# A change to a kernel

A Trainium2 kernel in raw Bass. Each change is traced through the code before it is run; then its result is given, and at the end why.

## The inputs

From the reference program:

~~~python
kernel_name = 'mk_sandwich_d1_jaxref_r8_b0f2b5'
~~~

The reference program's inputs, by name, type and shape:

~~~text
L0_attn_x: float32 [8, 256, 256]
L0_attn_Wq: float32 [256, 256]
L0_attn_Wk: float32 [256, 64]
L0_attn_Wv: float32 [256, 64]
L0_attn_Wo: float32 [256, 256]
L0_attn_b_out: float32 [256]
L0_ffn_w_router: float32 [8, 256]
L0_ffn_wg: float32 [8, 640, 256]
L0_ffn_wu: float32 [8, 640, 256]
L0_ffn_wd: float32 [8, 256, 640]
L0_ffn_sg: float32 [2, 640, 256]
L0_ffn_su: float32 [2, 640, 256]
L0_ffn_sd: float32 [2, 256, 640]
~~~

## The kernel

This version passes the check below. Parts that the changes do not touch are left out, as marked.

~~~python
from contextlib import ExitStack
import concourse.bass as bass
from concourse import mybir
F32 = mybir.dt.float32
F32R = mybir.dt.float32r
BF16 = mybir.dt.bfloat16
U32 = mybir.dt.uint32
ALU = mybir.AluOpType
ACT = mybir.ActivationFunctionType
AXX = mybir.AxisListType.X
P = 128
NB = 8
NT = 16
NG = 8
NE = 8
IC = 5
TG = 4
BLK = 256
NK = (2 * NT * P + NE * (BLK - 1)) // BLK
SUB = 2 * NK
DENSE = TG * IC
LAST = DENSE + IC * NK
NC = LAST + DENSE
PIECES = ((0, 2), (2, 4), (4, 5))
EPS = 1e-5
LEAD = 7
START = -18
LAG = 16
EARLY = 55
JOIN = 64
LAST4 = NT - 4
SCALE = 8 ** -0.5
FRONT = [("f_stats", -101), ("f_dev", -97), ("f_norm", -90), ("f_turn", -85), ("f_qkv", -77), ("f_rope", -77),
         ("f_first", -69), ("f_second", -67), ("f_third", -65), ("q0", -53), ("q1", -56), ("k", -49)]
BACK = [("b_turn", 47), ("b_out", 51), ("b_stats", 51), ("b_dev", 51), ("b_norm", 56), ("b_add", 59),
        ("b_stats2", 59), ("b_dev2", 59), ("b_norm2", 66), ("b_turn2", 71), ("b_route", 75)]
ORDER = "2 s0 s1 b s2 c v a m0 t w m1 m2 m3 s3"
PICKS = ((0, 14), (14, 2))
PICK = {4: [(0, k) for k in range(4)], 5: [(0, 4), (0, 5)], 6: [(0, 6), (0, 7)], 7: [(0, 8)],
        8: [(1, k) for k in range(9)]}
CHOOSE = {9: (0, 1, 2), 11: (3, 4, 5, 6, 7, 8, 9), 12: (10, 11, 12), 13: (13, 14, 15), 14: (16, 17), 15: (18, 19),
          17: (20,), 18: (21, 22)}
def sequence(c):
    return 0 if c < DENSE else 1 + (c - DENSE) // IC if c < LAST else NK + 1
def plan():
# ... lines 46 to 50 left out
    def sides(n):
        for b in range(NB):
            for stages, lag in ((FRONT, LAG), (BACK, 16)):
                for what, at in stages:
                    for T in range(2):
                        if n == max(32 * b + at + lag * T, 4 * START):
                            out.append((what, 2 * b + T))
    def step(n):
        firsts = ahead.get(n, [])
        for o in ORDER.split():
            if o == "2" and 0 <= n < 64:
                out.append(("pass2", n))
            if o in "abc":
                out.extend(("pass1", k, "abc".index(o)) for k in firsts)
            if o == "w" and 0 <= n - 2 < 64:
                out.append(("weigh", n - 2))
                if n % 2:
# ... lines 68 to 139 left out
            out.extend(("finish", LAST4 + t) for t in range(4))
    return out
def banks(stages):
    use, count, ring, turn = {}, [0] * 8, (3, 4, 5), 0
    for s in stages:
        if s[0] == "ring":
            ring = s[1]
        elif s[0] in ("f_turn", "f_qkv", "q0", "q1", "k", "pass1", "turn", "back", "b_turn", "b_out", "b_turn2", "b_route"):
            b = ring[turn % len(ring)]
            turn += 1
            count[b] += 1
            use[s] = (b, count[b])
        elif s[0] == "pass2":
            count[0] += 1
            use[s] = (0, count[0])
        elif s[0] == "up" and not DENSE <= s[1] < LAST:
            b = 2 * (s[1] % 2)
            for m in range(2):
                count[b + m] += 1
                use["up", s[1], m] = (b + m, count[b + m])
        elif s[0] == "up":
            b = s[1] % 4
            count[b] += 1
            use[s] = (b, count[b])
        elif s[0] in ("xt", "rank", "token"):
            b = {"rank": 6, "token": 7}.get(s[0], 6 + s[1] % 2)
            count[b] += 1
            use[s] = (b, count[b])
        elif s[0] == "down" and s[1] % IC == 0:
            for b in (4 + sequence(s[1]) % 2,) if DENSE <= s[1] < LAST else (4, 5):
                count[b] += 1
                use["down", s[1], b] = (b, count[b])
    return use
class Waits:
    def __init__(self, eng):
        self.eng, self.known = eng, {}
    def wait_ge(self, sem, value):
        if value > self.known.get(sem, 0):
            self.eng.wait_ge(sem, value)
            self.known[sem] = value
def build(nc, x, wqkv, wo, bout, wr, wsh, wa, wb, wc, rope, cf32, cbf, crf, out):
    ctx = ExitStack()
    with ctx:
        def sem(name):
            return ctx.enter_context(nc.semaphore(name))
        def sb(name, shape, dt, stack=ctx):
            return stack.enter_context(nc.sbuf_tensor(name, shape, dt))
        PS = ctx.enter_context(nc.psum_tensor("PS", [P, 4096], F32))
        def bank(b, lo=0, hi=512):
            return PS[:, 512 * b + lo:512 * b + hi]
        X1 = sb("X1", [P, NT, 256], F32)
        XH = sb("XH", [P, 2, NT * P], F32R)
        XL = sb("XL", [P, 2, NT * P], F32R)
        RAW = sb("RAW", [P, 3840], F32)
        BN = sb("BN", [P, 48, 6], F32)
        MV = sb("MV", [P, 48, 2], F32)
        VE = sb("VE", [P, 48], F32)
        RS = sb("RS", [P, 48], F32)
        mhalf = sb("mhalf", [P, 1], F32)
        CF = sb("CF", [P, 512], F32)
        identf = CF[:, 0:128]
        LT = CF[:, 128:192]
# ... lines 202 to 206 left out
        CR = sb("CR", [P, 256], BF16)
        ES = sb("ES", [P, NT, NE], F32)
        CMB = sb("CMB", [P, NT, NE], F32)
        CTX = sb("CTX", [P, 2, 2, 256], F32)
        CTT = sb("CTT", [P, 2, 256], F32)
        YY = sb("YY", [P, 2, 256], F32)
        BO = sb("BO", [P, 256], F32)
        WO = sb("WO", [P, 2, 256], F32)
        WRF = sb("WRF", [P, 16], F32)
        WRH = sb("WRH", [P, 16], F32R)
        WRL = sb("WRL", [P, 16], F32R)
        att = ExitStack()
        def ab(name, shape, dt):
            return sb(name, shape, dt, att)
        QC = ab("QC", [P, 2, 32, 64], BF16)
        KC = ab("KC", [P, 2, NG, 2, 64], BF16)
        WQ = ab("WQ", [P, 2, 384], F32)
        ROPE = ab("ROPE", [P, 2, 16], F32)
        XN = ab("XN", [P, 2, 256], F32)
        XNT = ab("XNT", [P, 2, 256], F32)
        RQ = ab("RQ", [P, 2, 384], F32)
        RA = ab("RA", [P, 2, 320], F32)
        RB = ab("RB", [P, 2, 320], F32)
        RR = ab("RR", [P, 2, 320], F32)
        RT = ab("RT", [P, 2, 320], F32)
        QT = ab("QT", [P, 3, 16, 256], BF16)
        KAB = ab("KAB", [P, 3, NG, 2, 256], BF16)
        VZ = ab("VZ", [P, 4, 2, 4, 96], F32)
        YC = ab("YC", [P, 2, 256], F32)
        RC = ab("RC", [P, 2, 8], F32)
        NMT = ab("NMT", [48, 2, 256], BF16)
        NM = ab("NM", [P, 2, 2, 16], F32)
        NR = ab("NR", [P, 2, 16], F32)
        NBF = ab("NBF", [P, 2, 48], BF16)
        PF = ab("PF", [P, 3, 1536], F32)
        CB = ab("CB", [P, 2 * 128], BF16)
        ident = CB[:, 0:128]
        maskn = CB[:, 128:256]
        att.close()
        WH = [sb("WH0", [P, 3840], F32R)]
        WL = [sb("WL0", [P, 3840], F32R)]
        SS = sb("SS", [P, 2, 512], F32)
        HF = sb("HF", [P, 2, 512], F32)
        HH = sb("HH", [P, 4, 512], F32R)
        HL = sb("HL", [P, 4, 512], F32R)
        ACC = sb("ACC", [P, NT, 256], F32)
        early = ExitStack()
        RK = sb("RK", [P, 3, 1024], F32, early)
        E46 = sb("E46", [P, 2 * NT, SUB], BF16, early)
        OHV = sb("OHV", [P, 2 * NT, 2, SUB], BF16, early)
        ALO = sb("ALO", [P, 2 * NT, P], BF16, early)
        early.close()
        late = ExitStack()
        YG = sb("YG", [P, NT - 1, 2, 256], F32, late)
# ... lines 261 to 263 left out
        SG = sb("SG", [P, 3, 128], F32)
        SM = sb("SM", [P, 2, 16], F32)
        SELB = sb("SELB", [P, NT, NE], BF16)
        CNT = sb("CNT", [P, 8], F32)
        C64 = sb("C64", [P, 64], F32)
        NBK = sb("NBK", [P, 8], F32)
        BASE = sb("BASE", [P, 8], F32)
        END = sb("END", [P, 8], F32)
        SL = sb("SL", [P, NT, NE], F32)
        EQ = sb("EQ", [P, NT, NE], F32)
        SAB = sb("SAB", [P, 2, NT], F32)
        SUMS = sb("SUMS", [P, NT], F32)
        WAB = sb("WAB", [P, 2, NT], F32)
        SIDX = sb("SIDX", [P, 2 * NT], U32)
        LOU = sb("LOU", [P, 2, 2 * NT], U32)
        LOF = sb("LOF", [P, 2, 2 * NT], F32)
        IDS = sb("IDS", [P, 2 * SUB], F32)
        XIDX = sb("XIDX", [P, SUB], U32)
        GE = sb("GE", [P, NK, NE], F32)
        EB = sb("EB", [P, NK], F32)
        WIDX = sb("WIDX", [P, NK], U32)
        XG = sb("XG", [P, 2, 2, 256], F32)
        XGH = sb("XGH", [P, 2, 512], F32R)
        XGL = sb("XGL", [P, 2, 512], F32R)
        YO = sb("YO", [P, 2, 2, 256], F32)
        XN2 = nc.dram_tensor("xn2", (NT * P, 256), F32, kind="Internal").ap()
        YS = nc.dram_tensor("ys", (SUB * P, 256), F32, kind="Internal").ap()
        full = [sem(f"full{b}") for b in range(8)]
        free = [sem(f"free{b}") for b in range(8)]
# ... lines 293 to 299 left out
        d_yg = [sem(f"d_yg{i}") for i in range(NT)]
        picked = [sem(f"picked{k}") for k in range(2)]
        dn4, l_acc = sem("dn4"), sem("l_acc")
        zero, zpad = sem("zero"), sem("zpad")
        f_st, f_mv, f_ve, f_rs, f_xn = (sem(n) for n in ("f_st", "f_mv", "f_ve", "f_rs", "f_xn"))
        b_st, b_mv, b_ve, b_rs, b_yn, b_x1 = (sem(n) for n in ("b_st", "b_mv", "b_ve", "b_rs", "b_yn", "b_x1"))
        c_st, c_mv, c_ve, c_rs, c_x2, c_xh = (sem(n) for n in ("c_st", "c_mv", "c_ve", "c_rs", "c_x2", "c_xh"))
# ... lines 307 to 309 left out
        k_1, k_2, k_3, k_4, k_5 = (sem(f"k_{k}") for k in range(1, 6))
        v_1 = sem("v_1")
        n_0, n_1, n_2, n_3 = (sem(f"n_{k}") for k in range(4))
        pv, sums, zeroed, ev = (sem(n) for n in ("pv", "sums", "zeroed", "ev"))
        wrs, w_hi, w_lo, h_hi, h_lo, dn, rt, x_hi, ymix = (
            sem(n) for n in ("wrs", "w_hi", "w_lo", "h_hi", "h_lo", "dn", "rt", "x_hi", "ymix"))
        silu, rs_, w_idx = sem("silu"), sem("slots"), sem("w_idx")
        stages = plan()
        use = banks(stages)
        def wide(mask, k):
            return mask.unsqueeze(1).broadcast_to([P, k, 128])
        def parts_of(i):
            T = i % 2
            r = RQ[:, T, :]
            return (T, r, VZ[:, (i // 2) % 4, T, :, :].rearrange("p a (m x) -> p a m x", x=48), r[:, 320:384].rearrange("p (a m d) -> p a m d", m=2, d=8),
                    RR[:, i % 2, :].rearrange("p (h d) -> p h d", d=8),
                    RT[:, i % 2, :].rearrange("p (h d) -> p h d", d=8),
                    QC[:, T, :, :].rearrange("p h (s d) -> p h s d", d=8),
                    KC[:, T, :, :, :].rearrange("p h u (s d) -> p h u s d", d=8)[:, :, 0, :, :])
        def wide_of(c):
            return 256 if DENSE <= c < LAST else 512
        def mixed(e, c):
            if 0 <= c:
                b, k = use["up", c] if wide_of(c) == 256 else use["up", c, 1]
                e.wait_ge(free[b], k)
        def read(e, key):
            if key in use:
                b, k = use[key]
                e.wait_ge(free[b], k)
        def made(e, key):
            if key in use:
                b, k = use[key]
                e.wait_ge(full[b], k)
        block = ctx.enter_context(nc.Block())
        @block.tensor
        def _(eng):
            e = Waits(eng)
            def mm(o, l, r, start, stop=True):
                return eng.matmul(o, l, r, start=start, stop=stop, skip_group_check=True)
            def take(key):
                b, k = use[key]
                e.wait_ge(free[b], k - 1)
                return b
            def half_turn(key, src, idn):
                c = take(key)
                for k in range(2):
                    t = eng.transpose(bank(c, 128 * k, 128 * k + 128), src[:, 128 * k:128 * k + 128], idn)
                t.then_inc(full[c], 1)
            def pass2(n):
                b, g = n // 8, n % 8
                u = b % 3
                for k in range(6):
                    e.wait_ge(d_nm[k], 16 * (n // 4 + 1))
                z = take(("pass2", n))
                for a in range(2):
                    o = bank(z + a).rearrange("p (j t) -> p j t", j=2)
                    mm(o, KAB[:, u, g, a, 0:128], QT[:, u, 2 * g:2 * g + 2, :], True)
                o = bank(z + 2).rearrange("p (a j t) -> p a j t", a=2, j=2)
                for a in range(2):
                    t = mm(o[:, a, :, :], KAB[:, u, g, a, 128:256], QT[:, u, 2 * g:2 * g + 2, 128:256], a == 0)
                t.then_inc(full[z], 1)
            def pass1(n, part):
                b, g = n // 8, n % 8
                u = b % 3
                for T in range(2):
                    read(e, ("q0", 2 * b + T))
                    read(e, ("q1", 2 * b + T))
                    read(e, ("k", 2 * b + T))
                c = take(("pass1", n, part))
                if part == 0:
                    mm(bank(c).rearrange("p (a t) -> p a t", a=4), ident, wide(maskn, 4), True, False)
                    for j in range(2):
                        t = mm(bank(c, 256 * j, 256 * j + 256), QT[:, u, 2 * g + j, 0:128],
                               KAB[:, u, g, :, 0:128], False)
                else:
                    j = part - 1
                    o = bank(c).rearrange("p (a t) -> p a t", a=2)
                    mm(o[:, :, 128:256], ident, wide(maskn, 2), True, False)
                    t = mm(bank(c), QT[:, u, 2 * g + j, 128:256],
                           KAB[:, u, g, :, :].rearrange("p a t -> p (a t)"), False)
                t.then_inc(full[c], 1)
            def weigh(n):
                b, g = n // 8, n % 8
                h, m = n // 2, n % 2
                e.wait_ge(zeroed, 2 * n + 2)
                e.wait_ge(v_1, 2 * b + 2)
                if m == 0:
                    e.wait_ge(ev, h - 1)
                for kb in range(2):
                    for r in range(4):
                        j, a = r // 2, r % 2
                        at = 1024 + 256 * a + 128 * j if kb else 512 * a + 256 * j
                        n_q = 128 if kb else 256
                        o = PS[32 * r:32 * r + 32, 512 * (6 + h % 2) + 128 * kb:512 * (6 + h % 2) + 256]
                        t = mm(o, VZ[:, b % 4, kb, g // 2, 32 * m:32 * m + 32], PF[:, n % 3, at:at + n_q],
                               m + kb == 0, m == 1 and kb == 1)
                t.then_inc(pv, 1)
            def spread(key, ready, src):
                i = key[1]
                e.wait_ge(ready, i + 1)
                e.wait_ge(d_cb, 16)
                c = take(key)
                o = bank(c).bitcast(BF16)
                for n in range(8):
                    t = eng.transpose(o[:, 128 * n:128 * n + 128], src(n), ident)
                t.then_inc(full[c], 1)
            def up(c):
                q, ic = sequence(c), c % IC
                hi, lo = WH[q % 2], WL[q % 2]
                if c < 2:
                    e.wait_ge(free[0], use["pass2", 63][1])
                e.wait_ge(w_lo, IC * q + ic + 1)
                block = DENSE <= c < LAST
                if block:
# ... lines 424 to 466 left out
            def ranks():
                e.wait_ge(picked[0], 9)
                e.wait_ge(picked[1], 9)
                e.wait_ge(d_cr, 16)
                c = take(("rank", 0))
                mm(bank(c, 0, 128), CR[:, 0:128], SELB[:, :, :], True)
                for t in range(NT - 1):
                    mm(bank(c, 8 * t + 8, 128).rearrange("p (t e) -> p t e", e=8), CR[:, 128:256],
                       SELB[:, t, :].unsqueeze(1).broadcast_to([P, NT - 1 - t, NE]), False)
                for t in range(NT):
                    m = mm(bank(c, 128, 136), CR[:, 128:256], SELB[:, t, :], False)
                m.then_inc(full[c], 1)
            def tokens():
                e.wait_ge(rt, 20)
                c = take(("token", 0))
                for j in range(2 * NT):
                    m = mm(bank(c, 0, 2 * SUB), ALO[:, j, :], OHV[:, j, :, :].rearrange("p v s -> p (v s)"), j == 0, j == 2 * NT - 1)
                m.then_inc(full[c], 1)
            def turn_block(k):
                e.wait_ge(d_xg[k % 2], 32 * (k // 2 + 1))
                c = take(("xt", k))
                for q in range(2):
                    for h in range(2):
                        at = 256 * h + 128 * q
                        t = eng.transpose(bank(c, at, at + 128), XG[:, k % 2, q, 128 * h:128 * h + 128], identf)
                t.then_inc(full[c], 1)
            for s in stages:
# ... lines 494 to 498 left out
                elif what == "f_qkv":
# ... lines 500 to 502 left out
                    for k in range(2):
                        t = mm(bank(c, 0, 384), XNT[:, i % 2, 128 * k:128 * k + 128], WQ[:, k, :], k == 0, k == 1)
                    t.then_inc(full[c], 1)
                elif what in ("q0", "q1"):
                    m = int(what[1])
                    spread(s, q_4, lambda n: QC[:, i % 2, 16 * m + 2 * n:16 * m + 2 * n + 2, :].rearrange("p h d -> p (h d)"))
                elif what == "k":
                    spread(s, k_5, lambda n: KC[:, i % 2, n, :, :].rearrange("p u d -> p (u d)"))
                elif what == "pass1":
                    pass1(i, s[2])
                elif what == "turn":
                    e.wait_ge(n_3, i + 1)
                    c = take(s)
                    o = bank(c, 0, 128).bitcast(BF16)
                    for T in range(2):
                        t = eng.transpose(o[0:48, 128 * T:128 * T + 128], NBF[:, T, :], ident)
                    t.then_inc(full[c], 1)
                elif what == "pass2":
                    pass2(i)
                elif what == "weigh":
                    weigh(i)
                elif what == "back":
                    e.wait_ge(ev, i + 1)
                    half_turn(s, YC[:, i % 2, :], identf)
                elif what == "b_turn":
# ... lines 528 to 563 left out
        def _(eng):
# ... lines 565 to 567 left out
            def copy(o, i):
                return eng.activation(o, i, ACT.Copy)
            for s in stages:
# ... lines 571 to 573 left out
                if what == "f_turn":
                    made(e, s)
                    made(e, ("f_qkv", i - 2))
                    copy(XNT[:, i % 2, :], bank(c, 0, 256)).then_inc(free[c], 1)
                elif what == "f_qkv":
                    made(e, s)
                    e.wait_ge(r_a, i - 1)
                    e.wait_ge(v_1, i - 1)
                    copy(RQ[:, i % 2, :], bank(c, 0, 384)).then_inc(free[c], 1)
                elif what in ("q0", "q1"):
                    b, T, m = i // 2, i % 2, int(what[1])
                    made(e, s)
                    made(e, ("pass2", 8 * (b - 2) - 1))
                    copy(QT[:, b % 3, 8 * m:8 * m + 8, 128 * T:128 * T + 128],
                         bank(c).bitcast(BF16).rearrange("p (n t) -> p n t", t=128)).then_inc(free[c], 1)
                elif what == "k":
                    b, T = i // 2, i % 2
                    kv = bank(c).bitcast(BF16).rearrange("p (n t) -> p n t", t=128)
                    made(e, s)
                    made(e, ("pass2", 8 * (b - 2) - 1))
                    e.wait_ge(zpad, 2 * (b % 3) + 2)
                    copy(KAB[0:64, b % 3, :, 0, 128 * T:128 * T + 128], kv[0:64])
                    copy(KAB[64:128, b % 3, :, 1, 128 * T:128 * T + 128], kv[64:128]).then_inc(free[c], 1)
                elif what == "turn":
                    made(e, s)
                    for r in range(6):
                        e.wait_ge(d_nm[r], 16 * (i - 1))
                    copy(NMT[:, i % 2, :], bank(c, 0, 128).bitcast(BF16)[0:48, :]).then_inc(free[c], 1)
                elif what == "pass2":
                    made(e, s)
                    e.wait_ge(pv, i - 2)
                    eng.activation(PF[:, i % 3, :], PS[:, 512 * c:512 * c + 1536], ACT.Exp, scale=SCALE).then_inc(free[c], 1)
                elif what == "weigh" and i % 2:
                    h = i // 2
                    e.wait_ge(pv, i + 1)
                    made(e, ("back", h - 2))
                    copy(YC[:, h % 2, :], bank(6 + h % 2, 0, 256)).then_inc(ev, 1)
                elif what == "b_turn":
                    made(e, s)
                    made(e, ("b_out", i - 2))
                    copy(CTT[:, i % 2, :], bank(c, 0, 256)).then_inc(free[c], 1)
                elif what == "b_turn2":
                    made(e, s)
                    copy(XH[:, :, 128 * i:128 * i + 128],
                         bank(c, 0, 256).rearrange("p (k t) -> p k t", k=2)).then_inc(c_xh, 1)
                elif what == "b_route":
                    made(e, s)
                    copy(ES[:, i, :], bank(c, 0, 8)).then_inc(free[c], 1)
                elif what == "split":
                    q, m = s[1], s[2]
# ... lines 624 to 668 left out
        def _(eng):
            e = Waits(eng)
            def normed(o, src, i):
                return eng.tensor_scalar(o, src, MV[:, i, 0:1], RS[:, i:i + 1], ALU.subtract, ALU.mult)
            def rope_part(i):
                T, r, vb, v, R, Rt, Q, K = parts_of(i)
                qk = r[:, 0:320].rearrange("p (h d) -> p h d", d=8)
                C = ROPE[:, T, 0:8].unsqueeze(1).broadcast_to([P, 40, 8])
                S = ROPE[:, T, 8:16].unsqueeze(1).broadcast_to([P, 40, 8])
                rb = RB[:, T, :].rearrange("p (h d) -> p h d", d=8)
                read(e, ("f_qkv", i))
                e.wait_ge(d_rp, 16)
                eng.tensor_tensor(RA[:, T, :].rearrange("p (h d) -> p h d", d=8), qk, C, ALU.mult)
                eng.tensor_tensor(rb[:, :, 0:4], qk[:, :, 4:8], S[:, :, 0:4], ALU.mult)
                eng.tensor_tensor(rb[:, :, 4:8], qk[:, :, 0:4], S[:, :, 4:8], ALU.mult).then_inc(r_a, 1)
            def first(i):
                T, r, vb, v, R, Rt, Q, K = parts_of(i)
                e.wait_ge(r_a, i + 1)
                eng.tensor_tensor(RR[:, T, :], RA[:, T, :], RB[:, T, :], ALU.add).then_inc(r_r, 1)
                e.wait_ge(r_r, i + 1)
                e.wait_ge(zero, 5)
                made(e, ("q0", i - 2))
                made(e, ("q1", i - 2))
                eng.tensor_copy(Q[:, :, 0:3, :], R[:, 0:32, :].unsqueeze(2).broadcast_to([P, 32, 3, 8])).then_inc(q_1, 1)
            def second(i):
                T, r, vb, v, R, Rt, Q, K = parts_of(i)
                made(e, ("k", i - 2))
                eng.tensor_copy(K[:, :, 0:4:3, :], R[:, 32:40, :].unsqueeze(2).broadcast_to([P, 8, 2, 8]))
                eng.tensor_copy(K[:, :, 5, :], R[:, 32:40, :]).then_inc(k_1, 1)
                e.wait_ge(q_1, i + 1)
                eng.tensor_tensor(Rt[:, 0:32, :], R[:, 0:32, :], Q[:, :, 0, :], ALU.subtract).then_inc(q_2, 1)
                e.wait_ge(k_1, i + 1)
                eng.tensor_tensor(Rt[:, 32:40, :], R[:, 32:40, :], K[:, :, 0, :], ALU.subtract).then_inc(k_2, 1)
            def third(i):
                T, r, vb, v, R, Rt, Q, K = parts_of(i)
                e.wait_ge(q_2, i + 1)
                eng.tensor_copy(Q[:, :, 3:5, :], Rt[:, 0:32, :].unsqueeze(2).broadcast_to([P, 32, 2, 8])).then_inc(q_3, 1)
                e.wait_ge(k_2, i + 1)
                eng.tensor_copy(K[:, :, 1:5:3, :], Rt[:, 32:40, :].unsqueeze(2).broadcast_to([P, 8, 2, 8])).then_inc(k_3, 1)
                e.wait_ge(q_3, i + 1)
                eng.tensor_tensor(Q[:, :, 5, :], Rt[:, 0:32, :], Q[:, :, 3, :], ALU.subtract).then_inc(q_4, 1)
                e.wait_ge(k_3, i + 1)
                eng.tensor_tensor(K[:, :, 2, :], Rt[:, 32:40, :], K[:, :, 1, :], ALU.subtract).then_inc(k_4, 1)
                e.wait_ge(k_4, i + 1)
                eng.tensor_copy(KC[:, T, :, 1, :], KC[:, T, :, 0, :]).then_inc(k_5, 1)
            def pass1(n, part):
                h, q = n // 4 % 2, n % 4
                c = use["pass1", n, part][0]
                made(e, ("pass1", n, part))
                e.wait_ge(n_1, n // 4 - 1)
                if part == 0:
                    o, i = NM[:, h, 0, 4 * q:4 * q + 4], bank(c).rearrange("p (h t) -> p h t", t=128)
                else:
                    at = 4 * q + 2 * (part - 1)
                    o, i = NM[:, h, 1, at:at + 2], bank(c).rearrange("p (a t) -> p a t", a=2)
                eng.tensor_reduce(o, i, AXX, ALU.max, negate=True).then_inc(free[c], 1)
            def neg(m, part):
                src = NM[:, m % 2, :, :].rearrange("p t (i a) -> p t a i", a=2)
                nb = NBF[:, :, :].rearrange("p t (a s i) -> p t a s i", a=2, s=3)
                nr = NR[:, :, :].rearrange("p t (a i) -> p t a i", a=2)
                if part == 0:
                    for k in range(4):
                        for a in range(3):
                            read(e, ("pass1", 4 * m + k, a))
                    made(e, ("turn", m - 1))
                    eng.tensor_copy(nb[:, :, :, 0, :], src).then_inc(n_0, 1)
                elif part == 1:
                    e.wait_ge(n_0, m + 1)
                    eng.tensor_tensor(nr, src, nb[:, :, :, 0, :], ALU.subtract).then_inc(n_1, 1)
                elif part == 2:
                    e.wait_ge(n_1, m + 1)
                    eng.tensor_copy(nb[:, :, :, 1, :], nr).then_inc(n_2, 1)
                else:
                    e.wait_ge(n_2, m + 1)
                    eng.tensor_tensor(nb[:, :, :, 2, :], nr, nb[:, :, :, 1, :], ALU.subtract).then_inc(n_3, 1)
            def divide(k):
                b, a = k // 4, k % 4
                c = use["back", k][0]
                src = bank(c, 0, 256).rearrange("p (t h x) -> p t h x", t=2, x=16)
                made(e, ("back", k))
                read(e, ("back", k - 1))
                eng.reciprocal(RC[:, :, :], src[:, :, :, 8]).then_inc(sums, 1)
                made(e, ("b_turn", 2 * b - 3))
                e.wait_ge(sums, k + 1)
                eng.tensor_tensor(CTX[:, b % 2, :, 64 * a:64 * a + 64].rearrange("p t (h d) -> p t h d", d=8), src[:, :, :, 0:8],
                                  RC[:, :, :].unsqueeze(3).broadcast_to([P, 2, 8, 8]), ALU.mult).then_inc(free[c], 1)
# ... lines 755 to 870 left out
            def up(c):
                n = wide_of(c)
                b, k = use["up", c] if n == 256 else use["up", c, 1]
                if n == 256:
                    e.wait_ge(silu, c - DENSE + 1)
                else:
                    read(e, ("up", c, 0))
                e.wait_ge(full[b], k)
                e.wait_ge(h_hi, c - 1)
                e.wait_ge(h_lo, c - 1)
                eng.tensor_tensor(HF[:, c % 2, 0:n], SS[:, c % 2, 0:n], bank(b, 512 - n, 512) if n == 256 else bank(b),
                                  ALU.mult).then_inc(free[b], 1)
# ... lines 883 to 896 left out
            def mix(i):
                tg, q = i // 4, i % 4
                b, k = use["down", IC * tg, 4 + q // 2]
                e.wait_ge(free[b], k)
                e.wait_ge(rt, 23)
                e.wait_ge(d_yg[i], 32)
                for k in range(2):
                    e.wait_ge(ymix, 2 * i + k)
                    eng.scalar_tensor_tensor(out=ACC[:, i, :], in0=YG[:, i % (NT - 1), k, :], scalar=WAB[:, k, i:i + 1], in1=ACC[:, i, :],
                                             op0=ALU.mult, op1=ALU.add).then_inc(ymix, 1)
            for s in stages:
# ... lines 908 to 914 left out
                elif what == "f_norm":
                    e.wait_ge(f_rs, i + 1)
                    made(e, ("f_turn", i - 2))
                    normed(XN[:, i % 2, :], X1[:, i, :], i).then_inc(f_xn, 1)
# ... lines 919 to 923 left out
                    second(i)
                elif what == "f_third":
                    third(i)
                elif what == "pass1":
                    pass1(i, s[2])
                elif what == "neg":
                    neg(i, s[2])
                elif what == "back":
                    divide(i)
                elif what == "b_out":
# ... lines 934 to 937 left out
                    e.wait_ge(d_xn[i % 2], 16 * (i // 2))
                    eng.tensor_tensor(YY[:, i % 2, :], bank(c, 0, 256), BO[:, :], ALU.add).then_inc(free[c], 1)
                elif what == "b_stats":
                    read(e, ("b_out", i))
# ... lines 942 to 1022 left out
        def _(eng):
# ... lines 1024 to 1033 left out
            def deviation(i, ve, rs, k):
                eng.tensor_scalar(VE[:, i:i + 1], MV[:, i, 1:2], EPS, None, ALU.add, ALU.bypass).then_inc(ve, 1)
                e.wait_ge(ve, k + 1)
                eng.tensor_tensor(RS[:, i:i + 1], VE[:, i:i + 1], mhalf[:, :], ALU.pow).then_inc(rs, 1)
            def weights(q, k):
                lo, hi = PIECES[k]
                e.wait_ge(w_idx, 1)
                e.wait_ge(w_lo, IC * (q - 1) + hi)
                eng.indirect_dma_start(RAW[:, 768 * lo:768 * hi], None, (wa, wb, wc)[k],
                                       bass.IndirectOffsetOnAxis(ap=WIDX[:, q - 1:q], axis=0)).then_inc(d_raw[k], 16)
            def block_rows(k):
                e.wait_ge(rt, 21)
                for t in range(2):
                    e.wait_ge(d_xn[t], 16 * NT // 2)
                if k >= 2:
                    made(e, ("xt", k - 2))
                for q in range(2):
                    eng.indirect_dma_start(XG[:, k % 2, q, :], None, XN2,
                                           bass.IndirectOffsetOnAxis(ap=XIDX[:, 2 * k + q:2 * k + q + 1], axis=0)).then_inc(d_xg[k % 2], 16)
            def results(i):
                e.wait_ge(d_ys[0], 16 * ((NK + 1) // 2))
                e.wait_ge(d_ys[1], 16 * (NK // 2))
                e.wait_ge(dn, LAST)
                if i == NT - 1:
                    e.wait_ge(ymix, 2)
                for k in range(2):
                    eng.indirect_dma_start(YG[:, i % (NT - 1), k, :], None, YS,
                                           bass.IndirectOffsetOnAxis(ap=SIDX[:, NT * k + i:NT * k + i + 1], axis=0)).then_inc(d_yg[i], 16)
            def causal(n):
                read(e, ("pass2", n))
                for o in (PF[:, n % 3, 0:1024].rearrange("p (h t) -> p h t", t=256)[:, :, 0:128],
                          PF[:, n % 3, 1024:1536].rearrange("p (h t) -> p h t", t=128)):
                    eng.affine_select(out=o, in_=o, pattern=[[0, 4], [1, 128]], base=0, channel_multiplier=-1,
                                      compare_op=ALU.is_ge, fill=0.0).then_inc(zeroed, 1)
            for s in stages:
                what, i = s[0], s[1]
                if what == "pass2":
                    causal(i)
                elif what == "f_dev":
                    e.wait_ge(f_mv, i + 1)
                    deviation(i, f_ve, f_rs, i)
                    if i in (1, 3, 5):
                        z = KAB[:, i // 2, :, :, :].bitcast(F32)
                        e.wait_ge(f_rs, i + 1)
                        eng.memset(z[64:128, :, 0, :], 0.0).then_inc(zpad, 1)
                        e.wait_ge(zpad, i)
                        eng.memset(z[0:64, :, 1, :], 0.0).then_inc(zpad, 1)
                        e.wait_ge(zpad, i + 1)
                elif what == "f_rope":
                    T, r, vb, v, R, Rt, Q, K = parts_of(i)
                    read(e, ("f_qkv", i))
                    e.wait_ge(pv, 8 * (i // 2 - 3))
                    eng.tensor_copy(vb[:, :, :, 0:8], v).then_inc(v_1, 1)
                elif what == "b_dev":
# ... lines 1088 to 1116 left out
            def load_x(b):
                eng.dma_start(X1[:, 2 * b:2 * b + 2, :],
                              x[256 * b:256 * b + 256, :].rearrange("(t p) d -> p t d", p=P)).then_inc(d_x[b], 16)
# ... lines 1120 to 1128 left out
            def shared(j, q):
                for k, (lo, hi) in enumerate(PIECES):
                    if q:
                        e.wait_ge(w_lo, IC * (q - 1) + hi)
                    eng.dma_start(RAW[:, 768 * lo:768 * hi], wsh[j, :, 768 * lo:768 * hi]).then_inc(d_sh[k], 16)
# ... lines 1134 to 1158 left out
def _constants():
# ... lines 1160 to 1170 left out
    cf[:, 321:353] = np.tile(np.arange(16), 2)
# ... lines 1172 to 1177 left out
    def bits(a):
        return (np.ascontiguousarray(a.astype(np.float32)).view(np.uint32) >> 16).astype(np.uint16)
    return rope, cf, bits(cb), bits(cr)
def kernel(L0_attn_x, L0_attn_Wq, L0_attn_Wk, L0_attn_Wv, L0_attn_Wo, L0_attn_b_out, L0_ffn_w_router,
# ... lines 1182 to 1210 left out
    for name, a in data.items():
        a = np.ascontiguousarray(a)
        arrays["in_" + name] = a
        args.append(nc.dram_tensor("in_" + name, a.shape, mybir.dt.from_np(a.dtype), kind="ExternalInput").ap())
    args.append(nc.dram_tensor("out_0", (2048, 256), F32, kind="ExternalOutput").ap())
# ... lines 1216 to 1219 left out
~~~

## The check

Each version is built for the chip and then run in the instruction-level simulator with its race detector on. The run must end, and the outputs must be finite and agree with the reference within bounds. A version can fail by a data race, a semaphore race, a deadlock, NaN or inf, wrong values, a read of memory that it has not written, or a refusal by the build. The simulator fills memory that was never written with NaN and refuses most reads of bytes that still belong to an earlier tile. The race detector takes semaphore waits and drains, with what follows from them, as order. Queue order serves between TensorE's matmuls and transposes, except in the row-tile case below; on another engine it does not order a compute instruction's write after an earlier compute instruction's read, whatever the distance. It also counts as data races, when nothing orders them, two engines on one PSUM bank and 32-partition quadrant, reads included; two matmuls from different row tiles of one tiling mode into one bank and quadrant; and two Pool instructions in which different Q7 cores both read or both write the same 16 partitions, the cores being counted from each operand's start partition. A wait on an engine's compute instruction covers its earlier compute instructions. Most reads of SBUF or PSUM bytes last written under another tensor's name are refused, padding included.

## Change 1, to the kernel above

~~~diff
--- before.py
+++ after.py
@@ -34,7 +34,7 @@
          ("f_first", -69), ("f_second", -67), ("f_third", -65), ("q0", -53), ("q1", -56), ("k", -49)]
 BACK = [("b_turn", 47), ("b_out", 51), ("b_stats", 51), ("b_dev", 51), ("b_norm", 56), ("b_add", 59),
         ("b_stats2", 59), ("b_dev2", 59), ("b_norm2", 66), ("b_turn2", 71), ("b_route", 75)]
-ORDER = "2 s0 s1 b s2 c v a m0 t w m1 m2 m3 s3"
+ORDER = "a 2 s0 d s1 b s2 v m0 t w m1 m2 m3 s3"
 PICKS = ((0, 14), (14, 2))
 PICK = {4: [(0, k) for k in range(4)], 5: [(0, 4), (0, 5)], 6: [(0, 6), (0, 7)], 7: [(0, 8)],
         8: [(1, k) for k in range(9)]}
@@ -60,8 +60,12 @@
         for o in ORDER.split():
             if o == "2" and 0 <= n < 64:
                 out.append(("pass2", n))
-            if o in "abc":
-                out.extend(("pass1", k, "abc".index(o)) for k in firsts)
+            if o == "a":
+                out.extend(("early", k) for k in firsts)
+            if o == "d":
+                out.extend(("tops", k) for k in firsts)
+            if o == "b":
+                out.extend(("late", k, a) for k in firsts for a in range(2))
             if o == "w" and 0 <= n - 2 < 64:
                 out.append(("weigh", n - 2))
                 if n % 2:
@@ -140,18 +144,15 @@
             out.extend(("finish", LAST4 + t) for t in range(4))
     return out
 def banks(stages):
-    use, count, ring, turn = {}, [0] * 8, (3, 4, 5), 0
+    use, count, ring, turn = {}, [0] * 8, (3, 4, 5, 6), 0
     for s in stages:
         if s[0] == "ring":
             ring = s[1]
-        elif s[0] in ("f_turn", "f_qkv", "q0", "q1", "k", "pass1", "turn", "back", "b_turn", "b_out", "b_turn2", "b_route"):
+        elif s[0] in ("f_turn", "f_qkv", "q0", "q1", "k", "early", "late", "turn", "back", "b_turn", "b_out", "b_turn2", "b_route"):
             b = ring[turn % len(ring)]
             turn += 1
             count[b] += 1
             use[s] = (b, count[b])
-        elif s[0] == "pass2":
-            count[0] += 1
-            use[s] = (0, count[0])
         elif s[0] == "up" and not DENSE <= s[1] < LAST:
             b = 2 * (s[1] % 2)
             for m in range(2):
@@ -230,7 +231,7 @@
         RR = ab("RR", [P, 2, 320], F32)
         RT = ab("RT", [P, 2, 320], F32)
         QT = ab("QT", [P, 3, 16, 256], BF16)
-        KAB = ab("KAB", [P, 3, NG, 2, 256], BF16)
+        KT = ab("KT", [P, 3, NG, 256], BF16)
         VZ = ab("VZ", [P, 4, 2, 4, 96], F32)
         YC = ab("YC", [P, 2, 256], F32)
         RC = ab("RC", [P, 2, 8], F32)
@@ -300,7 +301,7 @@
         d_yg = [sem(f"d_yg{i}") for i in range(NT)]
         picked = [sem(f"picked{k}") for k in range(2)]
         dn4, l_acc = sem("dn4"), sem("l_acc")
-        zero, zpad = sem("zero"), sem("zpad")
+        zero = sem("zero")
         f_st, f_mv, f_ve, f_rs, f_xn = (sem(n) for n in ("f_st", "f_mv", "f_ve", "f_rs", "f_xn"))
         b_st, b_mv, b_ve, b_rs, b_yn, b_x1 = (sem(n) for n in ("b_st", "b_mv", "b_ve", "b_rs", "b_yn", "b_x1"))
         c_st, c_mv, c_ve, c_rs, c_x2, c_xh = (sem(n) for n in ("c_st", "c_mv", "c_ve", "c_rs", "c_x2", "c_xh"))
@@ -310,7 +311,7 @@
         k_1, k_2, k_3, k_4, k_5 = (sem(f"k_{k}") for k in range(1, 6))
         v_1 = sem("v_1")
         n_0, n_1, n_2, n_3 = (sem(f"n_{k}") for k in range(4))
-        pv, sums, zeroed, ev = (sem(n) for n in ("pv", "sums", "zeroed", "ev"))
+        right0, top0, scored, expd, pv, sums, zeroed, ev = (sem(n) for n in ("right0", "top0", "scored", "expd", "pv", "sums", "zeroed", "ev"))
         wrs, w_hi, w_lo, h_hi, h_lo, dn, rt, x_hi, ymix = (
             sem(n) for n in ("wrs", "w_hi", "w_lo", "h_hi", "h_lo", "dn", "rt", "x_hi", "ymix"))
         silu, rs_, w_idx = sem("silu"), sem("slots"), sem("w_idx")
@@ -355,52 +356,69 @@
                 for k in range(2):
                     t = eng.transpose(bank(c, 128 * k, 128 * k + 128), src[:, 128 * k:128 * k + 128], idn)
                 t.then_inc(full[c], 1)
+            def side(n, a, lo, hi):
+                return KT[64 * a:64 * a + 64, n // 8 % 3, n % 8, lo:hi]
+            def heads(n, a, lo, hi):
+                g = n % 8
+                return QT[64 * a:64 * a + 64, n // 8 % 3, 2 * g:2 * g + 2, lo:hi]
+            def tops(k, c, a):
+                for j in range(2):
+                    at = 256 * j + 128 * a
+                    t = mm(bank(c, at, at + 128), heads(k, a, 0, 128)[:, j, :], side(k, a, 0, 128), False)
+                return t
+            def turned(n):
+                for T in range(2):
+                    read(e, ("q0", 2 * (n // 8) + T))
+                    read(e, ("q1", 2 * (n // 8) + T))
+                    read(e, ("k", 2 * (n // 8) + T))
+            def early(k):
+                turned(k)
+                c = take(("early", k))
+                mm(bank(c).rearrange("p (a t) -> p a t", a=4), ident, wide(maskn, 4), True, False)
+                if k < LEAD:
+                    tops(k, c, 0).then_inc(top0, 1)
+                    e.wait_ge(top0, k + 1)
+                    tops(k, c, 1).then_inc(full[c], 1)
             def pass2(n):
-                b, g = n // 8, n % 8
-                u = b % 3
                 for k in range(6):
                     e.wait_ge(d_nm[k], 16 * (n // 4 + 1))
-                z = take(("pass2", n))
+                e.wait_ge(expd, n)
+                o = [bank(a).rearrange("p (j t) -> p j t", j=2) for a in range(2)]
+                v = bank(2).rearrange("p (a j t) -> p a j t", a=2, j=2)
+                k = n + LEAD
+                c = use["early", k][0] if k < 64 else None
+                mm(v[:, 0, :, :], side(n, 0, 128, 256), heads(n, 0, 128, 256), True).then_inc(right0, 1)
+                mm(o[1], side(n, 1, 0, 128), heads(n, 1, 0, 256), True)
+                if k < 64:
+                    tops(k, c, 0).then_inc(top0, 1)
+                mm(o[0], side(n, 0, 0, 128), heads(n, 0, 0, 256), True).then_inc(scored, 1)
+                e.wait_ge(right0, n + 1)
+                mm(v[:, 1, :, :], side(n, 1, 128, 256), heads(n, 1, 128, 256), False).then_inc(scored, 1)
+                if k < 64:
+                    e.wait_ge(top0, k + 1)
+                    tops(k, c, 1).then_inc(full[c], 1)
+            def late(k):
+                cs = [take(("late", k, a)) for a in range(2)]
                 for a in range(2):
-                    o = bank(z + a).rearrange("p (j t) -> p j t", j=2)
-                    mm(o, KAB[:, u, g, a, 0:128], QT[:, u, 2 * g:2 * g + 2, :], True)
-                o = bank(z + 2).rearrange("p (a j t) -> p a j t", a=2, j=2)
-                for a in range(2):
-                    t = mm(o[:, a, :, :], KAB[:, u, g, a, 128:256], QT[:, u, 2 * g:2 * g + 2, 128:256], a == 0)
-                t.then_inc(full[z], 1)
-            def pass1(n, part):
-                b, g = n // 8, n % 8
-                u = b % 3
-                for T in range(2):
-                    read(e, ("q0", 2 * b + T))
-                    read(e, ("q1", 2 * b + T))
-                    read(e, ("k", 2 * b + T))
-                c = take(("pass1", n, part))
-                if part == 0:
-                    mm(bank(c).rearrange("p (a t) -> p a t", a=4), ident, wide(maskn, 4), True, False)
-                    for j in range(2):
-                        t = mm(bank(c, 256 * j, 256 * j + 256), QT[:, u, 2 * g + j, 0:128],
-                               KAB[:, u, g, :, 0:128], False)
-                else:
-                    j = part - 1
-                    o = bank(c).rearrange("p (a t) -> p a t", a=2)
-                    mm(o[:, :, 128:256], ident, wide(maskn, 2), True, False)
-                    t = mm(bank(c), QT[:, u, 2 * g + j, 128:256],
-                           KAB[:, u, g, :, :].rearrange("p a t -> p (a t)"), False)
-                t.then_inc(full[c], 1)
+                    mm(bank(cs[a]).rearrange("p (j t) -> p j t", j=2)[:, :, 128:256], ident, wide(maskn, 2), True, False)
+                for j in range(2):
+                    for a in range(2):
+                        t = mm(bank(cs[a], 256 * j, 256 * j + 256), heads(k, a, 128, 256)[:, j, :], side(k, a, 0, 256), False)
+                        if j:
+                            t.then_inc(full[cs[a]], 1)
             def weigh(n):
                 b, g = n // 8, n % 8
                 h, m = n // 2, n % 2
                 e.wait_ge(zeroed, 2 * n + 2)
                 e.wait_ge(v_1, 2 * b + 2)
                 if m == 0:
-                    e.wait_ge(ev, h - 1)
+                    e.wait_ge(ev, h)
                 for kb in range(2):
                     for r in range(4):
                         j, a = r // 2, r % 2
                         at = 1024 + 256 * a + 128 * j if kb else 512 * a + 256 * j
                         n_q = 128 if kb else 256
-                        o = PS[32 * r:32 * r + 32, 512 * (6 + h % 2) + 128 * kb:512 * (6 + h % 2) + 256]
+                        o = PS[32 * r:32 * r + 32, 512 * 7 + 128 * kb:512 * 7 + 256]
                         t = mm(o, VZ[:, b % 4, kb, g // 2, 32 * m:32 * m + 32], PF[:, n % 3, at:at + n_q],
                                m + kb == 0, m == 1 and kb == 1)
                 t.then_inc(pv, 1)
@@ -417,7 +435,7 @@
                 q, ic = sequence(c), c % IC
                 hi, lo = WH[q % 2], WL[q % 2]
                 if c < 2:
-                    e.wait_ge(free[0], use["pass2", 63][1])
+                    e.wait_ge(expd, 64)
                 e.wait_ge(w_lo, IC * q + ic + 1)
                 block = DENSE <= c < LAST
                 if block:
@@ -508,8 +526,10 @@
                     spread(s, q_4, lambda n: QC[:, i % 2, 16 * m + 2 * n:16 * m + 2 * n + 2, :].rearrange("p h d -> p (h d)"))
                 elif what == "k":
                     spread(s, k_5, lambda n: KC[:, i % 2, n, :, :].rearrange("p u d -> p (u d)"))
-                elif what == "pass1":
-                    pass1(i, s[2])
+                elif what == "early":
+                    early(i)
+                elif what == "late" and s[2] == 0:
+                    late(i)
                 elif what == "turn":
                     e.wait_ge(n_3, i + 1)
                     c = take(s)
@@ -583,31 +603,29 @@
                 elif what in ("q0", "q1"):
                     b, T, m = i // 2, i % 2, int(what[1])
                     made(e, s)
-                    made(e, ("pass2", 8 * (b - 2) - 1))
+                    e.wait_ge(scored, 16 * (b - 2))
                     copy(QT[:, b % 3, 8 * m:8 * m + 8, 128 * T:128 * T + 128],
                          bank(c).bitcast(BF16).rearrange("p (n t) -> p n t", t=128)).then_inc(free[c], 1)
                 elif what == "k":
                     b, T = i // 2, i % 2
                     kv = bank(c).bitcast(BF16).rearrange("p (n t) -> p n t", t=128)
                     made(e, s)
-                    made(e, ("pass2", 8 * (b - 2) - 1))
-                    e.wait_ge(zpad, 2 * (b % 3) + 2)
-                    copy(KAB[0:64, b % 3, :, 0, 128 * T:128 * T + 128], kv[0:64])
-                    copy(KAB[64:128, b % 3, :, 1, 128 * T:128 * T + 128], kv[64:128]).then_inc(free[c], 1)
+                    e.wait_ge(scored, 16 * (b - 2))
+                    copy(KT[:, b % 3, :, 128 * T:128 * T + 128], kv).then_inc(free[c], 1)
                 elif what == "turn":
                     made(e, s)
                     for r in range(6):
                         e.wait_ge(d_nm[r], 16 * (i - 1))
                     copy(NMT[:, i % 2, :], bank(c, 0, 128).bitcast(BF16)[0:48, :]).then_inc(free[c], 1)
                 elif what == "pass2":
-                    made(e, s)
+                    e.wait_ge(scored, 2 * i + 2)
                     e.wait_ge(pv, i - 2)
-                    eng.activation(PF[:, i % 3, :], PS[:, 512 * c:512 * c + 1536], ACT.Exp, scale=SCALE).then_inc(free[c], 1)
+                    eng.activation(PF[:, i % 3, :], PS[:, 0:1536], ACT.Exp, scale=SCALE).then_inc(expd, 1)
                 elif what == "weigh" and i % 2:
                     h = i // 2
                     e.wait_ge(pv, i + 1)
                     made(e, ("back", h - 2))
-                    copy(YC[:, h % 2, :], bank(6 + h % 2, 0, 256)).then_inc(ev, 1)
+                    copy(YC[:, h % 2, :], bank(7, 0, 256)).then_inc(ev, 1)
                 elif what == "b_turn":
                     made(e, s)
                     made(e, ("b_out", i - 2))
@@ -711,16 +729,17 @@
                 eng.tensor_tensor(K[:, :, 2, :], Rt[:, 32:40, :], K[:, :, 1, :], ALU.subtract).then_inc(k_4, 1)
                 e.wait_ge(k_4, i + 1)
                 eng.tensor_copy(KC[:, T, :, 1, :], KC[:, T, :, 0, :]).then_inc(k_5, 1)
-            def pass1(n, part):
-                h, q = n // 4 % 2, n % 4
-                c = use["pass1", n, part][0]
-                made(e, ("pass1", n, part))
-                e.wait_ge(n_1, n // 4 - 1)
-                if part == 0:
+            def pass1(key):
+                k = key[1]
+                h, q = k // 4 % 2, k % 4
+                c = use[key][0]
+                made(e, key)
+                e.wait_ge(n_1, k // 4 - 1)
+                if key[0] == "early":
                     o, i = NM[:, h, 0, 4 * q:4 * q + 4], bank(c).rearrange("p (h t) -> p h t", t=128)
                 else:
-                    at = 4 * q + 2 * (part - 1)
-                    o, i = NM[:, h, 1, at:at + 2], bank(c).rearrange("p (a t) -> p a t", a=2)
+                    o = NM[:, h, 1, 4 * q:4 * q + 4].rearrange("p (j a) -> p j a", a=2)[:, :, key[2]]
+                    i = bank(c).rearrange("p (j t) -> p j t", j=2)
                 eng.tensor_reduce(o, i, AXX, ALU.max, negate=True).then_inc(free[c], 1)
             def neg(m, part):
                 src = NM[:, m % 2, :, :].rearrange("p t (i a) -> p t a i", a=2)
@@ -728,8 +747,9 @@
                 nr = NR[:, :, :].rearrange("p t (a i) -> p t a i", a=2)
                 if part == 0:
                     for k in range(4):
-                        for a in range(3):
-                            read(e, ("pass1", 4 * m + k, a))
+                        read(e, ("early", 4 * m + k))
+                        for a in range(2):
+                            read(e, ("late", 4 * m + k, a))
                     made(e, ("turn", m - 1))
                     eng.tensor_copy(nb[:, :, :, 0, :], src).then_inc(n_0, 1)
                 elif part == 1:
@@ -924,8 +944,10 @@
                     second(i)
                 elif what == "f_third":
                     third(i)
-                elif what == "pass1":
-                    pass1(i, s[2])
+                elif what == "tops":
+                    pass1(("early", i))
+                elif what == "late":
+                    pass1(s)
                 elif what == "neg":
                     neg(i, s[2])
                 elif what == "back":
@@ -1060,7 +1082,7 @@
                     eng.indirect_dma_start(YG[:, i % (NT - 1), k, :], None, YS,
                                            bass.IndirectOffsetOnAxis(ap=SIDX[:, NT * k + i:NT * k + i + 1], axis=0)).then_inc(d_yg[i], 16)
             def causal(n):
-                read(e, ("pass2", n))
+                e.wait_ge(expd, n + 1)
                 for o in (PF[:, n % 3, 0:1024].rearrange("p (h t) -> p h t", t=256)[:, :, 0:128],
                           PF[:, n % 3, 1024:1536].rearrange("p (h t) -> p h t", t=128)):
                     eng.affine_select(out=o, in_=o, pattern=[[0, 4], [1, 128]], base=0, channel_multiplier=-1,
@@ -1072,13 +1094,6 @@
                 elif what == "f_dev":
                     e.wait_ge(f_mv, i + 1)
                     deviation(i, f_ve, f_rs, i)
-                    if i in (1, 3, 5):
-                        z = KAB[:, i // 2, :, :, :].bitcast(F32)
-                        e.wait_ge(f_rs, i + 1)
-                        eng.memset(z[64:128, :, 0, :], 0.0).then_inc(zpad, 1)
-                        e.wait_ge(zpad, i)
-                        eng.memset(z[0:64, :, 1, :], 0.0).then_inc(zpad, 1)
-                        e.wait_ge(zpad, i + 1)
                 elif what == "f_rope":
                     T, r, vb, v, R, Rt, Q, K = parts_of(i)
                     read(e, ("f_qkv", i))
~~~

### Trace

1. The hunks, in order.
   - `ORDER` becomes "a 2 s0 d s1 b s2 v ...".
   - `step` emits `early`, `tops` and `late` instead of `pass1`.
   - `banks`: the ring becomes (3,4,5,6), and `pass2` leaves `use`.
   - `KAB` (24576 B) becomes `KT` (12288 B). Semaphore `zpad` goes; `right0`, `top0`, `scored` and `expd` arrive.
   - TensorE: new `side`, `heads`, `tops`, `turned`, `early`, `pass2`, `late`. `weigh` uses bank 7 only, with `ev >= h`. `up` waits on `expd`.
   - ScalarE: q/k copies wait on `scored`; k is one copy; exp waits on `scored` and raises `expd`; YC reads bank 7.
   - VectorE: `pass1(key)` writes NM at a step of two; `neg` reads the new keys; dispatch changes.
   - Pool: `causal` waits on `expd`; the KAB memsets go.

2. Stage order. `ahead` is left out, so the step that holds a given k is not shown. The use of `n + LEAD` in `pass2` fits k = n+7. Under that, step 0 issues `early(7)` before `pass2(0)`. The `k` stage of block b, T=1, is at quarter 32b-33, step 8b-9, before `early(8b)` at step 8b-7. The `q1` and `q0` stages are earlier still. Every part of pass 1 is now before `v`, so `neg` cannot precede them.

3. Is the K=64 contraction the same sum? Partition half a of QT holds head 4g+2j+a, since `spread` turns heads 2n and 2n+1 into 128 rows. KAB held kv[0:64] in a=0 and kv[64:128] in a=1, with zeros elsewhere. `side` and `heads` take just rows 64a to 64a+63, so the dropped products were zeros. KT is written on all 128 partitions by the copy, for T=0 and T=1, before `turned` lets TensorE read. The removed memsets had no other reader, and their `f_rs` wait served only them. Values agree.

4. Row tiles in `pass2(n)`. Bank 0 gets tile 0 only and bank 1 tile 1 only. Bank 2 gets v[:,0] from tile 0, then v[:,1] from tile 64. Can these two meet? The first increments `right0` to n+1, and `e.wait_ge(right0, n + 1)` stands before the second. Its flag is False: the first cleared the bank's bits and set only columns 0-255, so columns 256-511 are overwritten, as the Trainium skill's PSUM page states.

5. Row tiles in the top bank. The mask fills 512 columns with start=True. `tops(k,c,0)` adds at columns 0 and 256; `tops(k,c,1)` adds at 128 and 384. Counts of `top0`: k=0..6 raise it to 7 in `early`; `pass2(0)` has k=7, raises it to 8 and waits for 8; `pass2(56)` has k=63 and waits for 64; `pass2(57)` has k=64 and skips. The second tile never runs beside the first.

6. `late(k)`: bank cs[a] gets only row tile a besides the full-height mask. The mask sets bits on columns 128-255 and 384-511. The N=256 products add there and overwrite 0-127 and 256-383. The mask is a different tiling mode from the 64-row tiles, so queue order carries it. Each full[cs[a]] rises once, on j=1.

7. Can `scored` be met by the wrong increments? `pass2(n)` gives two, one per row tile, on the last matmul of each tile into banks 0-2 (o[0] and v[:,1]). Exp n waits for 2n+2. The next pair sits behind `expd >= n+1`, which exp n raises, so no third increment comes early. No wait has an odd value. The q copy of block 3 waits for 16: `pass2(0..7)`, the previous owner of slot 0. Block 7 waits for 80, which is n=39, the last of block 4. Earlier `late` and `tops` reads of that slot precede these on TensorE in each tile.

8. Banks 0-2: exp n reads 0:1536 after both tiles. `pass2(n+1)` waits for `expd` n+1. `up(0)` and `up(1)` wait for `expd` 64, and free[0] no longer counts exp, matching `use`. `causal` waits for n+1.

9. Bank 7: `weigh(2h)` waits for `ev >= h`, so the copy of h-1 has ended. For h=0 nothing is needed; for h=31 it waits for 31. That copy is on ScalarE at stage weigh(2h-1), whose `pv` value 2h comes from the preceding TensorE weigh. No cycle. Bank 6 is now counted as ring, and `rank` takes it through free[6] with those counts included.

10. Ring deadlock? `early` holds a bank until VectorE's `tops` after s0. Apart from the first step, where f_turn and f_qkv of tile 0 are clamped to -72, quarter 0 holds only q1 as a ring user (-56), read by ScalarE. `late` takes two consecutive ring banks, whose former users are all earlier stages. One early per step cannot jam four banks. A step with many early keys would depend on `ahead`, unseen.

11. NM: old index 4q+2j+a held head pair j, side a. Now the view (j a)[:, :, a] writes 4q+a and 4q+2+a from bank a's j blocks of 256. Output and input are both two groups. `neg` waits for early and both lates. The turn after it orders the d_nm transfers behind all pass 1 reads.

12. Aliasing, in bytes from the start of `att`: QT ends at 57472, KT at 69760, VZ at 82048, YC at 84096, PF spans 85760-104192, CB ends at 104704. ACC spans 55296-71680 and now touches VZ; RK (to 83968) touches VZ and YC; E46, OHV and ALO touch PF. Who orders them? Dense down matmuls follow weigh 63 on TensorE, so results copied into ACC follow it, provided nothing else writes ACC earlier (left out). The `CHOOSE` work starts at chunk 9, after picks that need the routing of tile 15. That chain runs through back 31, `ev` 32 and `pv` 64. WH0 and WL0 (below 30720) keep their old overlaps. The `att` region shrinks.

13. `made` and `read` skip a key absent from `use`. A hidden use of ("pass2", n) or ("pass1", ...) would silently lose its wait. No printed line keeps one; the rest is unseen.

14. Operand legality: stationary and moving both start at partition 0 or 64, M is 128, N is at most 512 in one bank, all bf16. The reducer writes fp32 in SBUF from one PSUM input. All legal.

15. Weighing: no printed line fails. The riskiest access is the pair of row tiles into bank 2 and into the top bank, closed by `right0` and `top0`. Residual risk lies in `ahead`, hidden keyed waits and the shifted overlaps. The forecast is a pass; a lost order, hence a data race, would be the likeliest failure.

Verdict before the run: it passes the check (chance of passing: 77 in 100).

### Result

The version passed the check. It also gave the right result on a Trainium2 chip.

## Why change 1 passed

A near version failed with a data race:

~~~text
PsumBankConflict: PSUM bank conflict (core 0): PE WRITE(PS) and the earlier PE WRITE(PS) both use PSUM bank 5, partitions 0-31, and nothing orders them: the earlier instruction is PE instruction #67 and engine PE is only synchronized with PE instructions through #62. PSUM collision: two Tensor Engine matmuls from different row tiles (stationary operands at SBUF partitions 0 and 64, tiling mode 64x128) write the same PSUM bank quadrant (partitions 0-127 and 0-127) without ordering. The PE array runs different row tiles of one tiling mode concurrently; on trn2 this is NRT error 1004 (PSUM_COLLISION) at 4 or more fp32 columns per matmul and silently wrong sums at 1-2 columns.
[cut]
~~~

From that version to this one:

~~~diff
--- before.py
+++ after.py
@@ -312,5 +312,5 @@
         v_1 = sem("v_1")
         n_0, n_1, n_2, n_3 = (sem(f"n_{k}") for k in range(4))
-        scored, expd, pv, sums, zeroed, ev = (sem(n) for n in ("scored", "expd", "pv", "sums", "zeroed", "ev"))
+        right0, top0, scored, expd, pv, sums, zeroed, ev = (sem(n) for n in ("right0", "top0", "scored", "expd", "pv", "sums", "zeroed", "ev"))
         wrs, w_hi, w_lo, h_hi, h_lo, dn, rt, x_hi, ymix = (
             sem(n) for n in ("wrs", "w_hi", "w_lo", "h_hi", "h_lo", "dn", "rt", "x_hi", "ymix"))
@@ -375,11 +375,9 @@
                 turned(k)
                 c = take(("early", k))
-                if k >= LEAD:
-                    mm(bank(c).rearrange("p (a t) -> p a t", a=4), ident, wide(maskn, 4), True, False)
-                    return
-                for a in range(2):
-                    mm(bank(c).rearrange("p (j a t) -> p j a t", j=2, a=2)[:, :, a, :], ident, wide(maskn, 2), a == 0, False)
-                    t = tops(k, c, a)
-                t.then_inc(full[c], 1)
+                mm(bank(c).rearrange("p (a t) -> p a t", a=4), ident, wide(maskn, 4), True, False)
+                if k < LEAD:
+                    tops(k, c, 0).then_inc(top0, 1)
+                    e.wait_ge(top0, k + 1)
+                    tops(k, c, 1).then_inc(full[c], 1)
             def pass2(n):
                 for k in range(6):
@@ -390,11 +388,13 @@
                 k = n + LEAD
                 c = use["early", k][0] if k < 64 else None
+                mm(v[:, 0, :, :], side(n, 0, 128, 256), heads(n, 0, 128, 256), True).then_inc(right0, 1)
+                mm(o[1], side(n, 1, 0, 128), heads(n, 1, 0, 256), True)
                 if k < 64:
-                    tops(k, c, 0)
-                mm(o[1], side(n, 1, 0, 128), heads(n, 1, 0, 256), True)
-                mm(v[:, 0, :, :], side(n, 0, 128, 256), heads(n, 0, 128, 256), True)
+                    tops(k, c, 0).then_inc(top0, 1)
                 mm(o[0], side(n, 0, 0, 128), heads(n, 0, 0, 256), True).then_inc(scored, 1)
+                e.wait_ge(right0, n + 1)
                 mm(v[:, 1, :, :], side(n, 1, 128, 256), heads(n, 1, 128, 256), False).then_inc(scored, 1)
                 if k < 64:
+                    e.wait_ge(top0, k + 1)
                     tops(k, c, 1).then_inc(full[c], 1)
             def late(k):
~~~

The easiest place to break is a PSUM bank that receives both row tiles, `side(k, 0, ...)` and `side(k, 1, ...)`, whose stationary operands start at partitions 0 and 64. Queue order does not protect such a pair. That rule is in the message and in the check's text, and the Trainium skill's PSUM page also says that two TensorE writes from different row tiles of one tiling mode into one bank and quadrant raise the collision.

In `early`, the near version issued `tops(k, c, 0)`, a second mask and `tops(k, c, 1)` with no wait. Its report names bank 5, a ring bank, and stationary operands at 0 and 64. The earlier of the two writes is #67, and PE was synchronized only through #62. The pair is likely those two `tops` calls of an early prologue key, since the instruction number is low. The mask between them gave no order.

The passing version writes one mask, adds `.then_inc(top0, 1)` to the first call and puts `e.wait_ge(top0, k + 1)` before the second. `pass2` does the same for its top bank. For bank 2, `right0` and `e.wait_ge(right0, n + 1)` separate `v[:, 0, :, :]` from `v[:, 1, :, :]`. Banks 0 and 1, and each bank of `late`, receive one row tile apiece. The near version's bank 2 and its `pass2` top bank also lacked the wait, but its message does not reach them.

The trace in hindsight. The forecast was right. Steps 4 and 5 decided it: they found the two kinds of bank shared by row tiles and closed them with `right0` and `top0`, the semaphores missing from the near version. Recounted, `top0` reaches 7 after the prologue, 8 in `pass2(0)` and 64 in `pass2(56)`, and the byte offsets of step 12 hold. The pass settles, for this checker, the doubts about `ahead` (steps 2 and 10), the hidden keyed waits of step 13 and the shifted overlaps of step 12. All of these rested on left-out lines. The correct result on the chip is a separate observation and shows no collision error in that run.

To carry over. When a zero-padded full-height contraction is split into 64-row halves, list every PSUM bank that both halves write and look for a semaphore wait or an explicit drain between the two row tiles, because neither queue order nor a full-height matmul between them served as order in the near version.
